# A change to a kernel

A Trainium2 kernel in raw Bass. Each change is traced through the code before it is run; then its result is given, and at the end why.

## The inputs

The reference program's inputs, by name, type and shape:

~~~text
x: float32 [16, 128, 256]
ctx_2048: float32 [16, 128, 256]
L0_attn_wq: float32 [256, 256]
L0_attn_wk: float32 [256, 256]
L0_attn_wv: float32 [256, 256]
L0_attn_wo: float32 [256, 256]
L0_attn_bern_u: float32 [1, 16]
L0_ffn_router_w: float32 [32, 256]
L0_ffn_e_bias: float32 [32]
L0_ffn_W_gate: float32 [32, 256, 128]
L0_ffn_W_up: float32 [32, 256, 128]
L0_ffn_W_down: float32 [32, 128, 256]
L0_ffn_shared_gate: float32 [256, 256]
L0_ffn_shared_up: float32 [256, 256]
L0_ffn_shared_down: float32 [256, 256]
L1_attn_W_key: float32 [64, 256]
L1_attn_W_value: float32 [64, 256]
L1_attn_W_output: float32 [256, 64]
L1_attn_W_shift: float32 [256, 256]
L1_attn_gate: float32 [256]
L1_attn_time_decay: float32 [64]
L1_attn_time_first: float32 [64]
L1_attn_ln_gamma: float32 [256]
L1_attn_ln_beta: float32 [256]
L1_ffn_router_w: float32 [256, 8]
L1_ffn_gate_up_w: float32 [8, 256, 256]
L1_ffn_down_w: float32 [8, 128, 256]
L1_ffn_shared_gate_w: float32 [256, 128]
L1_ffn_shared_up_w: float32 [256, 128]
L1_ffn_shared_down_w: float32 [128, 256]
~~~

## The kernel

This version passes the check below. Parts that the changes do not touch are left out, as marked.

~~~python
from contextlib import ExitStack
import concourse.bass as bass
from concourse import mybir
F32 = mybir.dt.float32
I32 = mybir.dt.int32
U32 = mybir.dt.uint32
ALU = mybir.AluOpType
ACT = mybir.ActivationFunctionType
AX = mybir.AxisListType
NB, T, D = 16, 128, 256
KT = D // 128
EPS = 1e-5
# ... lines 13 to 20 left out
CONST_AT, CONST_COLS = {}, 0
# ... lines 22 to 68 left out
EX1, TOP1, I1 = 8, 2, 128
EXS = EX1 + 1
REGION1 = NB * T + T
TILES1 = NB * TOP1 + EX1 - 1
ROWS1 = EX1 * REGION1 + (EX1 - 1) * T
ROW1 = D + 1
def await_count(eng, sem, count):
    if isinstance(count, int) and count <= 0:
        return
    eng.wait_ge(sem, count)
# ... lines 79 to 86 left out
        self.sem, self.base, self.n = sem, 0, 0
    def did(self, ins):
        ins.then_inc(self.sem, 1)
        self.n += 1
# ... lines 91 to 94 left out
def pipeline(eng, step, head, unroll, last_phase, count=None, per_step=0, total=NB,
             past=0, per_turn=None, begun=0, between=None):
# ... lines 97 to 114 left out
        count.base, count.n = base + turns * n0, 0
# ... lines 116 to 119 left out
def decoder_kernel(nc, A, out):
    with ExitStack() as ctx:
        def keep(name, shape, dt=F32):
            return ctx.enter_context(nc.sbuf_tensor(name, shape, dt))
        def sem(name):
            return ctx.enter_context(nc.semaphore(name))
        bank = ctx.enter_context(nc.psum_tensor("bank", [128, 8, 512], F32))
# ... lines 127 to 130 left out
        rstd = keep("rstd", [128, NB])
# ... lines 132 to 134 left out
        def table(name, rows=128):
            at, width = CONST_AT[name]
            return const[0:rows, at:at + width]
# ... lines 138 to 144 left out
        dve_chain, act_chain = Count(sem("dve_done")), Count(sem("act_done"))
# ... lines 146 to 157 left out
        c_e = keep("c_e", [128, 2, 2, 4, 2 * D])
# ... lines 159 to 161 left out
        c_sq = c_q1[:, 0].rearrange("p o m -> p (o m)")
# ... lines 163 to 169 stand in the diff
            "sT_in_psum", "e_ready", "vT_ready", "pv_done", "inv_ready", "att_ready", "h_ready", "sqc_ready",
# ... lines 171 to 173 left out
        def sb(name, shape, dt=F32):
            return scope.enter_context(nc.sbuf_tensor(name, shape, dt))
# ... lines 176 to 182 left out
        ones = table("ones")
# ... lines 184 to 203 left out
        a_vp = sb("a_vp", [NK0, H0, 32])
# ... lines 205 to 234 left out
        wgu = sb("wgu", [128, EXS, KT, 2 * I0])
# ... lines 236 to 244 left out
        RG = 4
# ... lines 246 to 252 left out
        r_top = sb("r_top", [128, RG, 8])
        r_topi = sb("r_topi", [128, RG, 8], U32)
# ... lines 255 to 284 left out
        slots_zero, y_zero, y_used = sem("slots_zero"), sem("y_zero"), sem("y_used")
# ... lines 286 to 320 left out
        (f_loaded, f_pe, f_h_ready, f_hT_in_psum, f_hT_ready, f_shift_in_psum, f_xs_ready, f_var_ready,
         f_rstd_ready, f_z_ready, f_zT_in_psum, f_zT_ready, f_kv_in_psum, f_k_ready, f_wkvx_ready,
         f_state_ready, f_out_in_psum, f_gate_exp, f_setup) = (sem(x) for x in (
             "f_loaded", "f_pe", "f_h_ready", "f_hT_in_psum", "f_hT_ready", "f_shift_in_psum",
             "f_xs_ready", "f_var_ready", "f_rstd_ready", "f_z_ready", "f_zT_in_psum", "f_zT_ready",
# ... lines 326 to 353 stand in the diff
        o_y = both[:, 0:NB * TOP1 * D].rearrange("p (b k d) -> p b k d", b=NB, k=TOP1)
        l_sig = m_sig[:, :, :].rearrange("p a b -> p (a b)")
        l_hid = [r_t[:, :, :, :].rearrange("p a b c -> p (a b c)"), m_wdn[:, :, :].rearrange("p a b -> p (a b)")]
# ... lines 357 to 362 left out
        xp1_dram = nc.dram_tensor("xp1_dram", (ROWS1, ROW1), F32).ap()
# ... lines 364 to 374 left out
        def stats(dve, count, b, ready=None, way=0):
# ... lines 376 to 379 left out
        def stats_part(dve, count, b, part, ready=None, way=0):
# ... lines 381 to 389 left out
        def pool_rstd(pool, b, done, stats_of=None, ready=None):
            await_count(pool, stats_of or stats_ready, done + b + 1)
# ... lines 392 to 476 left out
        def attn_scalar(act):
            nc.scalar.preload_act_table_set("natural_log_exp_and_others")
            count = act_chain
            def step(n, u, uses):
# ... lines 481 to 492 left out
                if live(n, 0):
# ... lines 494 to 496 left out
                    nc.scalar.copy(a_hT[:, p0], src).then_inc(a_hT_ready, 1)
                    nc.scalar.copy(a_hTk[:, p0, :, 0:SINK], src[:, :, 0:SINK]).then_inc(a_hT_ready, 1)
                    nc.scalar.copy(a_hTk[:, p0, :, SINK:NK0], src[:, :, REC0:T]).then_inc(a_hT_ready, 1)
                if live(n, 3):
                    act.wait_ge(a_s_shifted, n - 2)
                    nc.scalar.activation(a_p[:, p1], a_p[:, p1], ACT.Exp,
                                         scale=HD0 ** -0.5).then_inc(a_p_ready, 1)
                if live(n, 1):
                    act.wait_ge(a_qkv_in_psum, n)
                    await_count(act, a_vp_ready, 2 * (n - VBUF))
                    nc.scalar.copy(a_v[:, (u - 1) % VBUF, :], bank[0:NK0, 2, 0:D]).then_inc(a_v_ready, 1)
                if live(n, 5):
# ... lines 509 to 512 left out
                    nc.scalar.activation(a_inv[:, :], a_inv[:, :], ACT.Exp,
                                         scale=-1.0).then_inc(a_inv_ready, 1)
            pipeline(act, step, 8, 4, 5, count, 1)
        def attn_vector(dve):
            count = dve_chain
            def step(n, u, uses):
# ... lines 519 to 525 left out
                if live(n, 0):
                    dve.wait_ge(rstd_ready, n + 1)
                    await_count(dve, a_hT_in_psum, n - 1)
                    nc.vector.tensor_scalar(a_h[:, p0, :], x_sb[:, n, :], moments[:, n, 0:1],
                                            rstd[:, bass.ds(n, 1)], ALU.subtract, ALU.mult).then_inc(a_h_ready, 1)
# ... lines 531 to 553 left out
                if live(n, 3):
# ... lines 555 to 559 left out
                    nc.vector.tensor_tensor(
                        a_p[:, p1].rearrange("p (b h) k -> p b h k", b=4), s_bank,
                        a_max[:, :].rearrange("p (b h) -> p b h", b=4).unsqueeze(3)
                        .to_broadcast([128, 4, 4, NK0]), ALU.subtract).then_inc(a_s_shifted, 1)
# ... lines 564 to 581 left out
                if live(n, 1):
# ... lines 583 to 587 left out
                    half = HD0 // 2
# ... lines 589 to 593 left out
                    count.did(nc.vector.tensor_tensor(
                        a_cos[:, :].rearrange("p (h c) -> p h c", h=heads), raw,
                        rope_cos.unsqueeze(1).to_broadcast([128, heads, HD0]), ALU.mult))
                    count.sync(dve)
                    nc.vector.tensor_tensor(a_qk[:, p1, :], a_cos[:, :], a_rot[:, :],
                                            ALU.add).then_inc(a_qk_ready, 1)
# ... lines 600 to 606 stand in the diff
                        nc.vector.tensor_tensor(
                            a_vp[:, :, :].rearrange("p (j o) c -> p j o c", o=2)[
# ... lines 609 to 655 left out
        def cross0_tensor(pe, done):
# ... lines 657 to 716 left out
            pe.wait_ge(pad_ready, 3)
            for t in range(NB + 3):
# ... lines 719 to 722 left out
                if t >= 3:
                    pe.wait_ge(S["vT_ready"], 2 * (t - 2))
                    pe.wait_ge(S["e_ready"], HX * (t - 3) + 4)
                    if t == 3:
                        pe.wait_ge(x_ready, done)
# ... lines 728 to 741 left out
        def exps(act, b, c, banks, par, scale):
            for j in range(4):
# ... lines 744 to 746 left out
                nc.scalar.activation(c_e[:, b % 2, par, j, :], bank[:, banks[j], :], ACT.Exp,
                                     scale=scale).then_inc(cross["e_ready"], 1)
# ... lines 749 to 752 left out
        def inverse(act):
            act_chain.sync(act)
            nc.scalar.activation(c_inv[:, :], c_inv[:, :], ACT.Exp, scale=-1.0).then_inc(cross["inv_ready"], 1)
        def cross0_scalar(act):
            S = cross
            for t in range(NB + 4):
                if t >= 4:
                    inverse_log(act, t - 4, 0)
                if 1 <= t <= NB:
                    act.wait_ge(S["mT_in_psum"], t)
                    await_count(act, S["q1_ready"], t - 1)
# ... lines 764 to 769 stand in the diff
        def attend(dve, b, c, pv, done):
            dve.wait_ge(cross["inv_ready"], c + 1)
            await_count(dve, x_ready, done + b)
            nc.vector.tensor_tensor(c_att[:, :], bank[:, pv, 0:D], c_inv[:, :],
                                    ALU.mult).then_inc(cross["att_ready"], 1)
        def cross0_vector(dve, done):
            S, count = cross, dve_chain
            def row_max(t, par, j):
                dve.wait_ge(S["s_in_psum"], HX * t + 4 * par + j + 1)
                if par == 0 and j == 0:
                    dve.wait_ge(pad_ready, 3)
                    await_count(dve, S["mT_in_psum"], t - 1)
                at = parity_rows(par, j)
# ... lines 783 to 786 left out
            for t in range(NB + 4):
                b = t - 4
                for par in range(2):
                    for j in range(4):
# ... lines 791 to 794 left out
                        if b >= 0 and par == 1 and j < 3:
                            if j == 0:
                                dve.wait_ge(x_ready, done + b + 1)
# ... lines 798 to 813 left out
        def cross0_prepare(pool, b):
# ... lines 815 to 819 left out
            for par in range(2):
                nc.gpsimd.tensor_scalar(
                    c_k[:, b % 4, par, :], c_ctx[:, b % 2, :], table("parity")[:, par:par + 1],
                    table("one_row")[:, par:par + 1], ALU.mult, ALU.add).then_inc(S["k_ready"], 1)
# ... lines 824 to 836 left out
        def cross0_gpsimd(pool, rdone):
            S = cross
            for t in range(NB + 5):
                if 1 <= t <= NB:
# ... lines 841 to 843 left out
                    nc.gpsimd.tensor_tensor(
                        c_q1[:, (t - 1) % 2].rearrange("p o m -> p (o m)"),
                        c_qm[:, (t - 1) % 2].rearrange("p o m -> p (o m)"), c_mx[:, :],
                        ALU.subtract).then_inc(S["q1_ready"], 1)
# ... lines 848 to 886 left out
        def cross1_tensor(pe, done):
            S = cross
            def scores_T(t, par):
# ... lines 890 to 893 left out
                for half in range(2):
                    for j in range(4):
# ... lines 896 to 906 left out
                        mm = nc.tensor.matmul(
                            bank[:, ring1(t, 5 * par + j), half * D:half * D + D],
                            head_rows(c_kn[:, b % 2, half * 128:half * 128 + 128], j),
                            head_rows(c_qn[:, b % 2, par, :], j), start=True, stop=True,
                            tile_position=(32 * j, 0))
                        if half == 1:
                            mm.then_inc(S["sT_in_psum"], 1)
            pe.wait_ge(f_xs_ready, NB)
            pe.wait_ge(f_wkvx_ready, NB)
# ... lines 916 to 922 stand in the diff
                    scores_T(t, 0)
                if t < NB:
# ... lines 925 to 927 left out
                    nc.tensor.matmul(bank[:, ring1(t, 4), :], table("group_ones"), c_sq[:, :],
                                     start=True, stop=True).then_inc(S["ss_in_psum"], 1)
                if 3 <= t < NB + 3:
                    pe.wait_ge(S["vT_ready"], 2 * (NB + t - 2))
                    pe.wait_ge(S["e_ready"], HX * (NB + t - 3) + 4)
                    if t == 3:
                        pe.wait_ge(x_ready, done)
# ... lines 935 to 963 stand in the diff
                    act.wait_ge(S["ss_ready"], t)
# ... lines 965 to 967 left out
                if 1 <= t <= NB:
                    count.sync(act)
                    nc.scalar.activation(c_ss[:, :], c_ss[:, :], ACT.Exp,
                                         scale=-0.5).then_inc(S["inv_norm"], 1)
# ... lines 972 to 975 left out
                if 7 <= t < NB + 7:
# ... lines 977 to 989 stand in the diff
                    await_count(dve, S["unit_ready"], 3 * (t - 1))
                    nc.vector.tensor_scalar(
                        c_h[:, t % 2, :], x_sb[:, t, :], moments[:, t, 0:1], rstd[:, t:t + 1],
                        ALU.subtract, ALU.mult).then_inc(S["h_ready"], 1)
# ... lines 994 to 997 left out
                if 1 <= t <= NB:
# ... lines 999 to 1003 left out
                    for par in range(2):
                        nc.vector.scalar_tensor_tensor(
                            c_qn[:, p1, par, :], c_h[:, p1, :], table("parity")[:, par:par + 1],
# ... lines 1007 to 1011 left out
                                            ALU.max).then_inc(S["ss_ready"], 1)
# ... lines 1013 to 1037 stand in the diff
                    nc.gpsimd.tensor_copy(rows1[:, :, :, D], table("back_to1").rearrange("p (b k) -> p b k", k=TOP1)
                                          ).then_inc(back_to_ready, 1)
# ... lines 1040 to 1049 left out
                    residual(pool, t - 4, NB + t - 4)
                if 2 <= t < NB + 2:
# ... lines 1052 to 1061 stand in the diff
                    load_context(sp, t, NB + t, (cross["unit_ready"], 3 * (t - 1)))
                if t >= 1:
                    load_contextT(sp, t - 1, NB + t - 1)
        def shared_tensor(pe, done):
            def step(n, u, uses):
# ... lines 1067 to 1094 left out
                if live(n, 2):
                    pe.wait_ge(m_hidT_ready, n - 1)
                    await_count(pe, x_ready, done + n - 2)
# ... lines 1098 to 1105 left out
                    nc.tensor.matmul(rank, table("before"), r_chosen[:, :, :], start=True, stop=False)
# ... lines 1107 to 1116 left out
        def shared_scalar(act, done):
            def step(n, u, uses):
                if live(n, 1):
                    act.wait_ge(m_gu_in_psum, n)
                    await_count(act, m_hid_ready, n - 2)
                    nc.scalar.activation(m_sig[:, (u - 1) % 2, :], bank[:, SGU[(u - 1) % 2], 0:SH0],
                                         ACT.Sigmoid).then_inc(m_sig_ready, 1)
# ... lines 1124 to 1134 left out
                if live(n, 0):
                    act.wait_ge(m_logit_in_psum, n + 1)
                    await_count(act, r_taken, uses(RG, RG))
                    nc.scalar.activation(r_score[:, u % RG, :], bank[:, 1, 0:EX0],
                                         ACT.Sigmoid).then_inc(m_s_ready, 1)
# ... lines 1140 to 1142 left out
        def shared_vector(dve, done):
# ... lines 1144 to 1227 left out
            def step(n, u, uses):
                nonlocal experts
                if live(n, 0):
                    dve.wait_ge(rstd_ready, done + n + 1)
                    nc.vector.tensor_scalar(
                        rows[:, n, 0:D], x_sb[:, n, :], moments[:, n, 0:1],
                        rstd[:, bass.ds(n, 1)], ALU.subtract, ALU.mult).then_inc(m_h_ready, 1)
# ... lines 1235 to 1256 left out
            seq(nc.vector.memset(r_seen[:, :], 0.0))
# ... lines 1258 to 1264 stand in the diff
                    pool.wait_ge(m_slot_ready, b // RG + 1)
                    pool.wait_ge(m_h_ready, b + RG)
                for k in range(TOP0):
                    pool.indirect_dma_start(
                        out=xp_dram, out_offset=bass.IndirectOffsetOnAxis(ap=m_slot[:, b, k:k + 1], axis=0),
# ... lines 1270 to 1303 left out
        def expert_scalar(act):
            def step(n, u, uses):
# ... lines 1306 to 1310 left out
                if live(n, 2, EX0):
                    act.wait_ge(d_hidT_in_psum, n - 1)
                    await_count(act, d_y_in_psum, n - 3)
                    nc.scalar.copy(d_hidT[:, u % 2, :], bank[:, 2, 0:CAP]).then_inc(d_hidT_ready, 1)
                if live(n, 1, EX0):
                    act.wait_ge(d_gu_in_psum, n)
                    await_count(act, d_hid_ready, n - 1)
                    nc.scalar.activation(d_sig[:, :], bank[0:CAP, GU[(u - 1) % 2], 0:I0],
                                         ACT.Sigmoid).then_inc(d_sig_ready, 1)
# ... lines 1320 to 1432 left out
        def shift_scalar(act, done):
            count = act_chain
            def step(n, u, uses):
                p0, p1 = u % 2, (u - 1) % 2
                if live(n, 4):
# ... lines 1438 to 1440 left out
                    count.did(nc.scalar.activation(e, bank[0:NS, KV[p0], 0:T], ACT.Exp, bias=f_bias[:, 2:3],
                                                   scale=-1.0))
# ... lines 1443 to 1453 left out
                if live(n, 1):
# ... lines 1455 to 1457 left out
                    half = T // 2
                    nc.scalar.copy(f_hT[:, p1, :, 0:half], src[:, :, half:T]).then_inc(f_hT_ready, 1)
                    nc.scalar.copy(f_hT[:, p1, :, half:T], src[:, :, 0:half]).then_inc(f_hT_ready, 1)
            nc.scalar.preload_act_table_set("natural_log_exp_and_others")
            act.wait_ge(x_ready, done)
# ... lines 1463 to 1470 left out
            nc.scalar.activation(gate, gate, ACT.Exp, scale=-1.0).then_inc(f_gate_exp, 1)
# ... lines 1472 to 1474 left out
        def shift_vector(dve, done, rdone):
            count = dve_chain
            def step(n, u, uses):
                p0, p1 = u % 2, (u - 1) % 2
                if live(n, 3):
                    dve.wait_ge(f_rstd_ready, n - 2)
                    await_count(dve, f_zT_in_psum, n - 3)
                    nc.vector.tensor_scalar(
                        f_z[:, :], f_xs[:, p1, :], f_mom[:, p1, 0:1], f_rstd[:, p1:p1 + 1],
                        ALU.subtract, ALU.mult).then_inc(f_z_ready, 1)
                if live(n, 1):
                    dve.wait_ge(collect_rstd, n)
                    await_count(dve, f_hT_in_psum, n - 2)
                    nc.vector.tensor_scalar(
                        f_h[:, p1, :], x_sb[:, n - 1, :], moments[:, n - 1, 0:1],
                        rstd[:, bass.ds(n - 1, 1)], ALU.subtract, ALU.mult).then_inc(f_h_ready, 1)
# ... lines 1491 to 1524 left out
                if live(n, 5) and not live(n, 0):
                    dve.wait_ge(x_ready, done + n - 4)
                    stats(dve, count, n - 5)
                if live(n, 0):
                    dve.wait_ge(y_in[u % GB], 16 * uses(0, GB))
                    beside = live(n, 5)
                    for k in range(TOP0):
# ... lines 1532 to 1539 left out
                        if beside and k < 3:
                            if k == 0:
                                dve.wait_ge(x_ready, done + n - 4)
# ... lines 1543 to 1573 left out
                    pool_rstd(pool, n, 0, collect_stats, collect_rstd)
# ... lines 1575 to 1581 stand in the diff
        def route_logits(pe, r):
            pe.wait_ge(l_hT_ready, r + 1)
            for t in range(KT):
                mm = nc.tensor.matmul(bank[:, 3, D:D + EX1], l_hT[:, t, r, :], l_wr[:, t, :],
                                      start=(t == 0), stop=(t == KT - 1))
# ... lines 1587 to 1609 stand in the diff
            pe.wait_ge(l_hid_ready, g + 1)
            for q in range(2 * g, 2 * g + 2):
                await_count(pe, x_ready, done + 2 * (q - 1))
                for i in range(2):
                    b = 2 * (q % 2) + i
                    mm = nc.tensor.matmul(bank[:, (2, 5)[q % 2], i * D:i * D + D], l_hid[g % 2][:, b * T:b * T + T],
                                          wdn[:, EX1, :], start=True, stop=True)
                mm.then_inc(l_out_in_psum, 1)
        def keep_hT(act, r):
            act.wait_ge(l_hT_in_psum, r + 1)
            nc.scalar.copy(l_hT[:, :, r, :], bank[:, 3, 0:D].rearrange("p (t c) -> p t c", t=KT)
# ... lines 1621 to 1640 stand in the diff
            nc.vector.tensor_scalar(l_h[:, r % 2, :], x_sb[:, r, :], moments[:, r, 0:1], rstd[:, r:r + 1],
# ... lines 1642 to 1696 stand in the diff
            count.did(nc.vector.tensor_reduce(l_all[:, :], l_chosen[:, :, :].rearrange("p b e -> p e b"), AX.X,
# ... lines 1698 to 1707 stand in the diff
            else:
                ins.then_inc(l_seen_ready, 1)
        def shared_hidden(dve, g):
# ... lines 1711 to 1719 stand in the diff
            nc.vector.tensor_tensor(x_sb[:, 2 * q:2 * q + 2, :].rearrange("p b d -> p (b d)"), bank[:, (2, 5)[q % 2], :],
                                    x_sb[:, 2 * q:2 * q + 2, :].rearrange("p b d -> p (b d)"),
                                    ALU.add).then_inc(x_ready, 2)
        def plan_vector(dve):
            count = dve_chain
            tt, stt = nc.vector.tensor_tensor, nc.vector.scalar_tensor_tensor
# ... lines 1726 to 1734 stand in the diff
            seq(nc.vector.tensor_tensor_scan(l_tiles[:, 1, :], ones[:, 0:EX1], l_tiles[:, 0, :], 0.0,
                                             ALU.mult, ALU.add))
            seq(tt(l_past[:, :, :], table("tile").unsqueeze(2).to_broadcast([128, TILES1, EX1]),
                   l_tiles[:, 1, :].unsqueeze(1).to_broadcast([128, TILES1, EX1]), ALU.is_ge))
            seq(nc.vector.tensor_reduce(l_of[:, 0, :], l_past[:, :, :], AX.X, ALU.add))
            nc.vector.tensor_copy(l_expert[:, :], l_of[:, 0, :]).then_inc(l_plan_ready, 1)
            seq(tt(l_past[:, :, :], l_past[:, :, :],
                   l_tiles[:, 0, :].unsqueeze(1).to_broadcast([128, TILES1, EX1]), ALU.mult))
            seq(nc.vector.tensor_reduce(l_of[:, 1, :], l_past[:, :, :], AX.X, ALU.add))
            seq(stt(l_of[:, 1, :], l_of[:, 1, :], -float(T), table("tile_row"), ALU.mult, ALU.add))
# ... lines 1745 to 1751 stand in the diff
                    expert[n] = pe.value_load(l_expert[0:1, n:n + 1], min_val=0, max_val=EX1)
# ... lines 1753 to 1782 left out
        def tile_scalar(act):
            for n in range(TILES1 + 3):
# ... lines 1785 to 1790 left out
                if live(n, 1, TILES1):
                    act.wait_ge(d_gu_in_psum, c)
                    act.wait_ge(d_hid_ready, c - 2)
                    nc.scalar.activation(t_sig[:, (c - 1) % 2, :], bank[:, 6 + (c - 1) % 2, 0:I1],
                                         ACT.Sigmoid).then_inc(d_sig_ready, 1)
# ... lines 1796 to 1825 left out
        def combine_vector(dve, done):
            dve.wait_ge(x_ready, done)
            for q in range(NB // 2):
                dve.wait_ge(ring_in[q], 32 * EX0 // RING + 16)
                for k in range(TOP1):
                    if k:
                        dve_chain.sync(dve)
                    ins = nc.vector.tensor_tensor(x_sb[:, 2 * q:2 * q + 2, :], o_y[:, 2 * q:2 * q + 2, k, :],
                                                  x_sb[:, 2 * q:2 * q + 2, :], ALU.add)
                    if k < TOP1 - 1:
# ... lines 1836 to 1842 stand in the diff
                    out=xp1_dram, out_offset=bass.IndirectOffsetOnAxis(ap=l_slot[:, b, k:k + 1], axis=0),
                    in_=rows1[:, b, k, :], in_offset=None, bounds_check=ROWS1 - 1,
                    oob_is_err=False).then_inc(l_sent, 16)
        def tile_gpsimd(pool):
            for n in range(TILES1):
# ... lines 1848 to 1851 left out
                pool.indirect_dma_start(
                    out=back1_dram, out_offset=bass.IndirectOffsetOnAxis(ap=t_to[:, n % YBUF:n % YBUF + 1], axis=0),
# ... lines 1854 to 1867 stand in the diff
                sp.wait_ge(d_to_ready, c - XBUF + 1)
                first = sp.value_load(l_row[0:1, n:n + 1], min_val=0, max_val=ROWS1 - T)
                sp.dma_start(d_x[:, c % XBUF, 0:ROW1],
                             xp1_dram[bass.ds(first, T), :]).then_inc(d_x_in[c % XBUF], 16)
# ... lines 1872 to 1884 left out
        def load_router_inputs(sp):
            for t, name in ((m_wr, "routerT"), (m_wgu, "shared_guT"), (m_wdn, "shared_downT")):
# ... lines 1887 to 1900 stand in the diff
        def load_back(sp, b):
# ... lines 1902 to 1907 left out
        def load_shift_inputs(sp):
# ... lines 1909 to 1911 left out
            sp.dma_start(f_gate[:, 0, :], A["gate"].to_broadcast([128, D])).then_inc(f_loaded, 16)
# ... lines 1913 to 1945 left out
        def _(pool):
            nc.gpsimd.memset(minus_half[:, :], -0.5).then_inc(const_ready, 1)
            nc.gpsimd.memset(zero_eps[:, 0:1], 0.0).then_inc(const_ready, 1)
# ... lines 1949 to 1955 stand in the diff
            pool.wait_ge(pad_ready, 3)
# ... lines 1957 to 1967 left out
        def _(sp):
# ... lines 1969 to 1972 left out
                sp.dma_start(t, A[name].rearrange("(t p) o -> p t o", p=128)).then_inc(w_loaded, 16)
# ... lines 1974 to 1979 stand in the diff
            expert_sync(sp)
# ... lines 1981 to 1983 left out
            sp.dma_start(l_wr[:, :, :], A["router1"].rearrange("(t p) o -> p t o", p=128)
                         ).then_inc(l_loaded, 16)
            for t in range(KT):
                sp.dma_start(wgu[:, 0:EX1, t, :],
                             A["gate_up"][:, t * 128:(t + 1) * 128, :].rearrange("e p i -> p e i")
                             ).then_inc(l_loaded, 16)
            sp.dma_start(wgu[:, EX1], A["shared1_gu"].rearrange("(t p) i -> p t i", p=128)
                         ).then_inc(l_loaded, 16)
            sp.dma_start(wdn[:, 0:EX1, :], A["down"].rearrange("e p o -> p e o")).then_inc(l_loaded, 16)
            sp.dma_start(wdn[:, EX1, :], A["shared1_down"]).then_inc(l_loaded, 16)
# ... lines 1994 to 2036 left out
~~~

## The check

Each version is built for the chip and then run in the instruction-level simulator with its race detector on. The run must end, and the outputs must be finite and agree with the reference within bounds. A version can fail by a data race, a semaphore race, a deadlock, NaN or inf, wrong values, a read of memory that it has not written, or a refusal by the build. The simulator fills memory that was never written with NaN and refuses most reads of bytes that still belong to an earlier tile.

## Change 1, to the kernel above

~~~diff
--- before.py
+++ after.py
@@ -163,7 +163,7 @@
         c_ss = c_q1[:, 1].rearrange("p o m -> p (o m)")
         c_qn = c_k[:, 2:4]
         c_kn = c_k[:, 1]
-        pad_ready = sem("pad_ready")
+        pad_ready, a_vp_zero = sem("pad_ready"), sem("a_vp_zero")
         cross = {k: [sem(f"c_{k}{i}") for i in range(m)] for k, m in (("ctx_in", 2), ("vT_in", 2))}
         cross |= {k: sem(f"c_{k}") for k in (
             "k_ready", "qm_ready", "s_in_psum", "max_ready", "mT_in_psum", "mx_ready", "q1_ready",
@@ -326,28 +326,28 @@
              "f_kv_in_psum", "f_k_ready", "f_wkvx_ready", "f_state_ready", "f_out_in_psum", "f_gate_exp",
              "f_setup"))
         l_wr = sb("l_wr", [128, KT, EX1])
+        LG = 2
         XT, HIDT = (3, 4), (5, 2)
-        l_ranks = bank[:, 3, D + 32:D + 32 + RG * EX1].rearrange("p (b e) -> p b e", e=EX1)
+        l_ranks = bank[:, 3, D + 32:D + 32 + LG * EX1].rearrange("p (b e) -> p b e", e=EX1)
         l_totals = bank[:, 3, D + 16:D + 16 + EX1]
         l_h = m_hc
         l_hT = h_all[:, :, :].rearrange("p (t b) c -> p t (b c)", t=KT).rearrange("p t (b c) -> p t b c", b=NB)
         spare = c_max[:, :, :, :, :].rearrange("p a b c d -> p (a b c d)")
-        l_logit = spare[:, 0:64].rearrange("p (a b c) -> p a b c", a=2, b=RG)
-        l_prob = spare[:, 64:72].rearrange("p (b c) -> p b c", b=RG)
-        l_scale = spare[:, 72:80].rearrange("p (b c) -> p b c", b=RG)
-        l_pick = spare[:, 88:96].rearrange("p (b c) -> p b c", b=RG)
-        l_rank = spare[:, 96:104].rearrange("p (b c) -> p b c", b=RG)
+        l_logit = spare[:, 0:16 * LG].rearrange("p (a b c) -> p a b c", a=2, b=LG)
+        l_prob = spare[:, 64:64 + 2 * LG].rearrange("p (b c) -> p b c", b=LG)
+        l_scale = spare[:, 72:72 + 2 * LG].rearrange("p (b c) -> p b c", b=LG)
+        l_pick = spare[:, 88:88 + 2 * LG].rearrange("p (b c) -> p b c", b=LG)
+        l_rank = spare[:, 96:96 + 2 * LG].rearrange("p (b c) -> p b c", b=LG)
         l_tiles = spare[:, 104:120].rearrange("p (a b) -> p a b", a=2)
-        l_hot = spare[:, 128:192].rearrange("p (a b c) -> p a b c", a=RG, b=TOP1)
-        l_t = spare[:, 192:256].rearrange("p (a b c) -> p a b c", a=RG, b=TOP1)
+        l_hot = spare[:, 128:128 + 16 * LG].rearrange("p (a b c) -> p a b c", a=LG, b=TOP1)
+        l_t = spare[:, 192:192 + 16 * LG].rearrange("p (a b c) -> p a b c", a=LG, b=TOP1)
         l_over = spare[:, 256:384].rearrange("p (a b) -> p a b", a=EX1)
         l_past = spare[:, 384:696].rearrange("p (a b) -> p a b", a=TILES1)
         l_of = spare[:, 696:774].rearrange("p (a b) -> p a b", a=2)
-        l_chosen = spare[:, 774:806].rearrange("p (a b) -> p a b", a=RG)
+        l_chosen = spare[:, 774:774 + 8 * LG].rearrange("p (a b) -> p a b", a=LG)
         l_seen = sb("l_seen", [128, EX1])
         l_all = sb("l_all", [128, EX1])
         l_slot = sb("l_slot", [128, NB, TOP1], U32)
-        l_fill = sb("l_fill", [128, EX1], I32)
         l_expert = sb("l_expert", [128, TILES1], I32)
         l_row = sb("l_row", [128, TILES1], I32)
         rows1 = both[:, 0:NB * TOP1 * ROW1].rearrange("p (b k d) -> p b k d", b=NB, k=TOP1)
@@ -600,7 +600,7 @@
                 if live(n, 4):
                     count.sync(dve)
                     await_count(dve, a_o_in_psum, n - 4)
-                    dve.wait_ge(pad_ready, 1)
+                    dve.wait_ge(a_vp_zero, 1)
                     for odd in range(2):
                         pick = [x.rearrange("p (j o c) -> p j o c", o=2, c=HD0)[:, :, odd, :]
                                 for x in (a_add[:, :], a_v[:, u % VBUF, :])]
@@ -764,6 +764,8 @@
                     nc.scalar.copy(c_mx[:, :], bank[:, ring0(t - 1, 16), :]).then_inc(S["mx_ready"], 1)
                 if t >= 4:
                     inverse(act)
+                if t == 2:
+                    act.wait_ge(slots_zero, 16 * 9)
                 if 2 <= t < NB + 2:
                     for par in range(2):
                         exps(act, t - 2, t - 2, [ring0(t, 4 + 8 * par + j) for j in range(4)], par, DX ** -0.5)
@@ -916,7 +918,7 @@
             pe.wait_ge(f_hT_ready, 2 * NB)
             pe.wait_ge(f_zT_ready, NB)
             pe.wait_ge(l_loaded, 16 * 6)
-            for t in range(NB + 12):
+            for t in range(NB + 9):
                 if 7 <= t < NB + 7:
                     turn_rows(pe, t - 7)
                 if 2 <= t < NB + 2:
@@ -935,29 +937,32 @@
                     pe.wait_ge(S["att_ready"], NB + t - 3)
                     weigh(pe, t - 3, 0, 0, 4)
                     weigh(pe, t - 3, 0, 1, 4)
-                if t >= NB + 3 and (t - NB - 3) % 2 == 0 and t < NB + 11:
-                    shared_gate_up(pe, (t - NB - 3) // 2)
+                if t == NB + 3:
+                    shared_gate_up(pe, 0)
                 if 7 <= t < NB + 7:
                     route_logits(pe, t - 7)
+                if t == NB + 6:
+                    shared_gate_up(pe, 1)
                 if 2 <= t < NB + 2:
                     scores_T(t, 1)
-                if t >= 12 and t % RG == 0 and t < NB + 12:
-                    rank_rows(pe, t // RG - 3)
+                if chosen_at(t, 8):
+                    rank_rows(pe, (t - 8) // LG - 1)
                 if 3 <= t < NB + 3:
                     pe.wait_ge(S["e_ready"], HX * (NB + t - 3) + 8)
                     weigh(pe, t - 3, 1, 0, 4)
                     weigh(pe, t - 3, 1, 1, 4).then_inc(S["pv_done"], 1)
-                if t == NB + 9:
-                    count_rows(pe)
-                if t >= NB + 4 and (t - NB - 4) % 2 == 0:
-                    shared_down(pe, (t - NB - 4) // 2, done + NB)
+            count_rows(pe)
+            for g in range(NB // RG):
+                shared_down(pe, g, done + NB)
+                if g + 2 < NB // RG:
+                    shared_gate_up(pe, g + 2)
         def cross1_scalar(act):
             S, count = cross, act_chain
-            for t in range(NB + 11):
+            for t in range(NB + 9):
                 if t == NB + 4:
                     nc.scalar.preload_act_table(ACT.Sigmoid)
-                if t >= 12 and t % RG == 0:
-                    pick_probs(act, t // RG - 3)
+                if chosen_at(t, 8):
+                    pick_probs(act, (t - 8) // LG - 1)
                 if 4 <= t < NB + 4:
                     inverse_log(act, NB + t - 4, 4)
                 if 1 <= t <= NB:
@@ -977,13 +982,15 @@
                     keep_logits(act, t - 7)
                 if 2 <= t < NB + 2:
                     exps(act, t - 2, NB + t - 2, [ring1(t, 5 + j) for j in range(4)], 1, 5.0)
-                if t >= NB + 4 and (t - NB - 4) % 2 == 0:
-                    shared_sigmoid(act, (t - NB - 4) // 2)
+                if t in (NB + 4, NB + 7):
+                    shared_sigmoid(act, (t - NB - 4) // 3)
+            for g in range(2, NB // RG):
+                shared_sigmoid(act, g)
         def cross1_vector(dve, done, rdone):
             S, count = cross, dve_chain
             count.did(nc.vector.memset(l_seen[:, :], 0.0))
             count.sync(dve)
-            for t in range(NB + 13):
+            for t in range(NB + LG + 8):
                 b = t - 4 if t < NB + 4 else -1
                 if t < NB:
                     dve.wait_ge(rstd_ready, rdone + t + 1)
@@ -1013,25 +1020,24 @@
                 if b >= 0:
                     dve.wait_ge(x_ready, done + b + 1)
                     stats(dve, count, b)
-                if 13 <= t:
-                    weighted_rows(dve, t - 13)
-                if t >= 11 and t % RG == 3 and t < NB + 11:
-                    top_picks(dve, t // RG - 2)
-                if t >= 12 and t % RG == 0 and t < NB + 12:
-                    row_scales(dve, t // RG - 3)
-                    row_slots(dve, t // RG - 3)
-                if t >= NB + 4 and (t - NB - 4) % 2 == 0 and t < NB + 12:
-                    shared_hidden(dve, (t - NB - 4) // 2)
-                if t >= NB + 5 and (t - NB - 5) % 2 == 0 and t < NB + 11:
-                    shared_add(dve, t - NB - 5)
-                    shared_add(dve, t - NB - 4)
-                if t == NB + 9:
-                    plan_vector(dve)
-            for q in range(NB // 2 - 2, NB // 2):
-                shared_add(dve, q)
+                if chosen_at(t, 7):
+                    top_picks(dve, (t - 7) // LG - 1)
+                if chosen_at(t, 8):
+                    row_scales(dve, (t - 8) // LG - 1)
+                    row_slots(dve, (t - 8) // LG - 1)
+                if t >= LG + 8:
+                    weighted_rows(dve, t - LG - 8)
+                if t in (NB + 4, NB + 7):
+                    shared_hidden(dve, (t - NB - 4) // 3)
+            plan_vector(dve)
+            for g in range(NB // RG):
+                shared_add(dve, 2 * g)
+                shared_add(dve, 2 * g + 1)
+                if g + 2 < NB // RG:
+                    shared_hidden(dve, g + 2)
         def cross1_gpsimd(pool, rdone):
             S = cross
-            for t in range(NB + 14):
+            for t in range(NB + LG + 9):
                 if t == 2:
                     pool.wait_ge(y_used, NB)
                     pool.wait_ge(rows_sent, 16 * NB * TOP0)
@@ -1052,10 +1058,11 @@
                     weights_padded(pool, t - 2, NB + t - 2)
                 if 5 <= t < NB + 5:
                     pool_rstd(pool, t - 5, rdone + NB)
-                if t == 13:
+                if t == LG + 9:
                     pool.wait_ge(back_to_ready, 2)
-                if 14 <= t < NB + 14:
-                    send_rows(pool, t - 14)
+                    pool.wait_ge(slots_zero, 16 * 14)
+                if t >= LG + 9:
+                    send_rows(pool, t - LG - 9)
         def cross1_sync(sp):
             for t in range(NB + 1):
                 if t < NB:
@@ -1258,7 +1265,7 @@
             for n in range(NB + RG):
                 step(n, n, buffer_uses(n))
         def dispatch_gpsimd(pool):
-            pool.wait_ge(slots_zero, 16 * 6)
+            pool.wait_ge(slots_zero, 16 * 14)
             pool.wait_ge(back_to_ready, 1)
             for b in range(NB):
                 if b % RG == 0:
@@ -1575,7 +1582,7 @@
         def turn_rows(pe, r):
             pe.wait_ge(l_h_ready, r + 1)
             await_count(pe, l_logit_ready, r)
-            await_count(pe, l_slot_ready, (r - 2) // RG)
+            await_count(pe, l_slot_ready, (r - 2) // LG)
             for t in range(KT):
                 mm = nc.tensor.transpose(bank[:, 3, t * T:(t + 1) * T], l_h[:, r % 2, t * 128:(t + 1) * 128], ident)
             mm.then_inc(l_hT_in_psum, 1)
@@ -1587,23 +1594,23 @@
             mm.then_inc(l_logit_in_psum, 1)
         def rank_rows(pe, g):
             pe.wait_ge(l_hot_ready, g + 1)
-            pe.wait_ge(l_logit_ready, min(RG * g + 6, NB))
+            pe.wait_ge(l_logit_ready, min(LG * g + LG + 2, NB))
             nc.tensor.matmul(l_ranks, table("before"), l_chosen[:, :, :], start=True, stop=False)
-            for b in range(RG - 1):
-                nc.tensor.matmul(l_ranks[:, b + 1:RG, :], ones,
-                                 l_chosen[:, b:b + 1, :].to_broadcast([128, RG - 1 - b, EX1]),
+            for b in range(LG - 1):
+                nc.tensor.matmul(l_ranks[:, b + 1:LG, :], ones,
+                                 l_chosen[:, b:b + 1, :].to_broadcast([128, LG - 1 - b, EX1]),
                                  start=False, stop=False)
-            nc.tensor.matmul(l_ranks, ones, l_seen[:, :].unsqueeze(1).to_broadcast([128, RG, EX1]),
+            nc.tensor.matmul(l_ranks, ones, l_seen[:, :].unsqueeze(1).to_broadcast([128, LG, EX1]),
                              start=False, stop=True).then_inc(l_rank_in_psum, 1)
         def count_rows(pe):
             pe.wait_ge(l_seen_ready, 1)
             nc.tensor.matmul(l_totals, ones, l_seen[:, :], start=True, stop=True).then_inc(l_rank_in_psum, 1)
         def shared_gate_up(pe, g):
             pe.wait_ge(l_hT_ready, RG * g + RG)
-            await_count(pe, l_hid_ready, g)
+            await_count(pe, l_hid_ready, g - 1)
             for half in range(2):
                 for t in range(KT):
-                    mm = nc.tensor.matmul(bank[:, half, :], wgu[:, EX1, t, half * I1:half * I1 + I1],
+                    mm = nc.tensor.matmul(bank[:, 6 * (g % 2) + half, :], wgu[:, EX1, t, half * I1:half * I1 + I1],
                                           l_hT[:, t, RG * g:RG * g + RG, :], start=(t == 0), stop=(t == KT - 1))
             mm.then_inc(l_gu_in_psum, 1)
         def shared_down(pe, g, done):
@@ -1621,20 +1628,24 @@
                            ).then_inc(l_hT_ready, 1)
         def keep_logits(act, r):
             act.wait_ge(l_logit_in_psum, r + 1)
-            await_count(act, l_hot_ready, r // RG - 1)
-            nc.scalar.copy(l_logit[:, r // RG % 2, r % RG, :], bank[:, 3, D:D + EX1]).then_inc(l_logit_ready, 1)
+            await_count(act, l_hot_ready, r // LG - 1)
+            nc.scalar.copy(l_logit[:, r // LG % 2, r % LG, :], bank[:, 3, D:D + EX1]).then_inc(l_logit_ready, 1)
+        def exp_probs(g):
+            return LG * g + LG + 8 < NB + 4
+        def chosen_at(t, lag):
+            return t >= LG + lag and (t - LG - lag) % LG == 0 and t < NB + lag
         def pick_probs(act, g):
             act.wait_ge(l_top_ready, g + 1)
             await_count(act, l_scale_ready, g)
-            if g < 2:
-                nc.scalar.activation(l_prob[:, :, :], r_top[:, :, 0:TOP1], ACT.Exp, scale=-1.0
+            if exp_probs(g):
+                nc.scalar.activation(l_prob[:, :, :], r_top[:, 0:LG, 0:TOP1], ACT.Exp, scale=-1.0
                                      ).then_inc(l_prob_ready, 1)
             else:
-                nc.scalar.activation(l_prob[:, :, :], r_top[:, :, 0:TOP1], ACT.Sigmoid).then_inc(l_prob_ready, 1)
+                nc.scalar.activation(l_prob[:, :, :], r_top[:, 0:LG, 0:TOP1], ACT.Sigmoid).then_inc(l_prob_ready, 1)
         def shared_sigmoid(act, g):
             act.wait_ge(l_gu_in_psum, g + 1)
             await_count(act, l_hid_ready, g)
-            nc.scalar.activation(l_sig[:, :], bank[:, 0, :], ACT.Sigmoid).then_inc(l_sig_ready, 1)
+            nc.scalar.activation(l_sig[:, :], bank[:, 6 * (g % 2), :], ACT.Sigmoid).then_inc(l_sig_ready, 1)
         def row_norm(dve, r, rdone):
             dve.wait_ge(rstd_ready, rdone + r + 1)
             await_count(dve, l_hT_in_psum, r - 1)
@@ -1642,55 +1653,55 @@
                                     ALU.subtract, ALU.mult).then_inc(l_h_ready, 1)
         def top_picks(dve, g):
             count = dve_chain
-            dve.wait_ge(l_logit_ready, RG * g + RG)
+            dve.wait_ge(l_logit_ready, LG * g + LG)
             await_count(dve, l_prob_ready, g)
             logit = l_logit[:, g % 2]
-            for b in range(RG):
+            for b in range(LG):
                 ins = nc.vector.max(r_top[:, b, :], logit[:, b, :])
-                if b < RG - 1:
+                if b < LG - 1:
                     count.did(ins)
             ins.then_inc(l_top_ready, 1)
             count.sync(dve)
             dve.wait_ge(l_top_ready, g + 1)
-            for b in range(RG):
+            for b in range(LG):
                 if b == 0:
                     hold(dve)
                 count.did(nc.vector.max_index(r_topi[:, b, :], r_top[:, b, :], logit[:, b, :]))
             count.sync(dve)
-            count.did(nc.vector.tensor_copy(l_pick[:, :, :], r_topi[:, :, 0:TOP1]))
+            count.did(nc.vector.tensor_copy(l_pick[:, :, :], r_topi[:, 0:LG, 0:TOP1]))
             count.sync(dve)
             await_count(dve, l_rank_in_psum, g)
             count.did(nc.vector.tensor_tensor(
-                l_hot[:, :, :, :], table("iota32")[:, 0:EX1].unsqueeze(1).unsqueeze(2).to_broadcast([128, RG, TOP1, EX1]),
-                l_pick[:, :, :].unsqueeze(3).to_broadcast([128, RG, TOP1, EX1]), ALU.is_equal))
+                l_hot[:, :, :, :], table("iota32")[:, 0:EX1].unsqueeze(1).unsqueeze(2).to_broadcast([128, LG, TOP1, EX1]),
+                l_pick[:, :, :].unsqueeze(3).to_broadcast([128, LG, TOP1, EX1]), ALU.is_equal))
             count.sync(dve)
             nc.vector.tensor_tensor(l_chosen[:, :, :], l_hot[:, :, 0, :], l_hot[:, :, 1, :],
                                     ALU.add).then_inc(l_hot_ready, 1)
         def row_scales(dve, g):
-            count, b0 = dve_chain, RG * g
+            count, b0 = dve_chain, LG * g
             dve.wait_ge(l_prob_ready, g + 1)
-            if g < 2:
+            if exp_probs(g):
                 count.did(nc.vector.tensor_scalar(l_prob[:, :, :], l_prob[:, :, :], 1.0, None, ALU.add))
                 count.sync(dve)
                 count.did(nc.vector.reciprocal(l_prob[:, :, :], l_prob[:, :, :]))
                 count.sync(dve)
-            await_count(dve, l_row_ready, TOP1 * RG * g)
+            await_count(dve, l_row_ready, TOP1 * LG * g)
             nc.vector.tensor_tensor(
-                l_scale[:, :, :], l_prob[:, :, :], rstd[:, b0:b0 + RG].unsqueeze(2).to_broadcast([128, RG, TOP1]),
+                l_scale[:, :, :], l_prob[:, :, :], rstd[:, b0:b0 + LG].unsqueeze(2).to_broadcast([128, LG, TOP1]),
                 ALU.mult).then_inc(l_scale_ready, 1)
         def weighted_rows(dve, b):
-            dve.wait_ge(l_scale_ready, b // RG + 1)
+            dve.wait_ge(l_scale_ready, b // LG + 1)
             if b == 0:
                 dve.wait_ge(back_to_ready, 2)
             for k in range(TOP1):
                 nc.vector.tensor_scalar(rows1[:, b, k, 0:D], x_sb[:, b, :], moments[:, b, 0:1],
-                                        l_scale[:, b % RG, k:k + 1], ALU.subtract,
+                                        l_scale[:, b % LG, k:k + 1], ALU.subtract,
                                         ALU.mult).then_inc(l_row_ready, 1)
         def row_slots(dve, g):
             count = dve_chain
             dve.wait_ge(l_rank_in_psum, g + 1)
             count.did(nc.vector.tensor_tensor(
-                l_t[:, :, :, :], l_hot[:, :, :, :], l_ranks.unsqueeze(2).to_broadcast([128, RG, TOP1, EX1]),
+                l_t[:, :, :, :], l_hot[:, :, :, :], l_ranks.unsqueeze(2).to_broadcast([128, LG, TOP1, EX1]),
                 ALU.mult))
             count.sync(dve)
             count.did(nc.vector.tensor_reduce(l_rank[:, :, :], l_t[:, :, :, :], AX.X, ALU.add))
@@ -1698,10 +1709,10 @@
                                               ALU.add))
             count.sync(dve)
             nc.vector.scalar_tensor_tensor(
-                l_slot[:, RG * g:RG * g + RG, :], l_pick[:, :, :], float(REGION1), l_rank[:, :, :],
+                l_slot[:, LG * g:LG * g + LG, :], l_pick[:, :, :], float(REGION1), l_rank[:, :, :],
                 ALU.mult, ALU.add).then_inc(l_slot_ready, 1)
             ins = nc.vector.tensor_tensor(l_seen[:, :], l_seen[:, :], l_all[:, :], ALU.add)
-            if RG * g + RG < NB:
+            if LG * g + LG < NB:
                 count.did(ins)
                 count.sync(dve)
                 dve.wait_ge(l_slot_ready, g + 1)
@@ -1711,9 +1722,9 @@
             count = dve_chain
             dve.wait_ge(l_sig_ready, g + 1)
             await_count(dve, l_out_in_psum, 2 * (g - 1))
-            count.did(nc.vector.tensor_tensor(l_sig[:, :], bank[:, 0, :], l_sig[:, :], ALU.mult))
+            count.did(nc.vector.tensor_tensor(l_sig[:, :], bank[:, 6 * (g % 2), :], l_sig[:, :], ALU.mult))
             count.sync(dve)
-            nc.vector.tensor_tensor(l_hid[g % 2], bank[:, 1, :], l_sig[:, :], ALU.mult).then_inc(l_hid_ready, 1)
+            nc.vector.tensor_tensor(l_hid[g % 2], bank[:, 6 * (g % 2) + 1, :], l_sig[:, :], ALU.mult).then_inc(l_hid_ready, 1)
         def shared_add(dve, q):
             dve.wait_ge(l_out_in_psum, q + 1)
             dve.wait_ge(l_row_ready, TOP1 * (2 * q + 2))
@@ -1726,9 +1737,7 @@
             def seq(ins):
                 count.did(ins)
                 count.sync(dve)
-            dve.wait_ge(l_rank_in_psum, NB // RG + 1)
-            stt(l_fill[:, :], table("iota32")[:, 0:EX1], float(REGION1), l_totals, ALU.mult, ALU.add
-                ).then_inc(l_plan_ready, 1)
+            dve.wait_ge(l_rank_in_psum, NB // LG + 1)
             seq(tt(l_over[:, :, :], l_totals.unsqueeze(2).to_broadcast([128, EX1, NB]),
                    table("tile_row")[:, 0:NB].unsqueeze(1).to_broadcast([128, EX1, NB]), ALU.is_gt))
             seq(nc.vector.tensor_reduce(l_tiles[:, 0, :], l_over[:, :, :], AX.X, ALU.add))
@@ -1745,7 +1754,7 @@
             stt(l_row[:, :], l_of[:, 0, :], float(REGION1), l_of[:, 1, :], ALU.mult, ALU.add
                 ).then_inc(l_plan_ready, 1)
         def tile_tensor(pe):
-            pe.wait_ge(l_plan_ready, 2)
+            pe.wait_ge(l_plan_ready, 1)
             expert = {}
             def chosen(n):
                 if n < TILES1:
@@ -1836,7 +1845,7 @@
                         dve_chain.did(ins)
                 ins.then_inc(x_ready, 2)
         def send_rows(pool, b):
-            pool.wait_ge(l_slot_ready, b // RG + 1)
+            pool.wait_ge(l_slot_ready, b // LG + 1)
             for k in range(TOP1):
                 pool.wait_ge(l_row_ready, TOP1 * b + k + 1)
                 pool.indirect_dma_start(
@@ -1854,14 +1863,8 @@
                     in_=t_y[:, n % YBUF, :], in_offset=None, bounds_check=TOP1 * NB * T - 1,
                     oob_is_err=False).then_inc(t_sent[n % 4], 16)
         def moe1_sync(sp):
-            sp.wait_ge(l_plan_ready, 1)
-            for e in range(EX1):
-                first = sp.value_load(l_fill[0:1, e:e + 1], min_val=0, max_val=EX1 * REGION1)
-                sp.dma_start(xp1_dram[bass.ds(first, T), :],
-                             xp1_dram[EX1 * REGION1:EX1 * REGION1 + T, :]).then_inc(l_loaded, 16)
-            sp.wait_ge(l_loaded, 16 * (6 + EX1))
             sp.wait_ge(l_sent, 16 * NB * TOP1)
-            sp.wait_ge(l_plan_ready, 3)
+            sp.wait_ge(l_plan_ready, 2)
             for n in range(TILES1):
                 c = EX0 + n
                 sp.wait_ge(d_xT_in_psum, c - XBUF + 1)
@@ -1887,14 +1890,20 @@
                 sp.dma_start(t[:, :, :], A[name].rearrange("(t p) o -> p t o", p=128)
                              ).then_inc(m_w_loaded, 16)
             sp.dma_start(m_bias[:, :], A["e_bias"].to_broadcast([128, EX0])).then_inc(m_w_loaded, 16)
+        def zero_regions(sp):
+            sp.wait_ge(pad_ready, 1)
+            flat = xp1_dram[:, :].rearrange("r d -> (r d)").rearrange("(p n) -> p n", p=128)
+            zero = c_e[:, 0].rearrange("p a b c -> p (a b c)")
+            for at in range(0, ROWS1 * ROW1 // 128, 4096):
+                width = min(4096, ROWS1 * ROW1 // 128 - at)
+                sp.dma_start(flat[:, at:at + width], zero[:, 0:width]).then_inc(slots_zero, 16)
         def zero_slots(sp):
             sp.wait_ge(y_zero, 1)
+            sp.wait_ge(slots_zero, 16 * 9)
             zero = g_y[:, :, :, :].rearrange("p b k d -> p (b k d)")
             for i in range(5):
                 sp.dma_start(xp_dram[i * 512:(i + 1) * 512, :].rearrange("(p r) d -> p (r d)", p=128),
                              zero[:, 0:4 * ROW]).then_inc(slots_zero, 16)
-            sp.dma_start(xp1_dram[EX1 * REGION1:ROWS1, :].rearrange("(p r) d -> p (r d)", p=128),
-                         zero[:, 0:(EX1 - 1) * ROW1]).then_inc(slots_zero, 16)
         def zero_back(sp, b):
             sp.dma_start(back_dram[b * 512:(b + 1) * 512, :].rearrange("(p r) d -> p (r d)", p=128),
                          g_y[:, b % GB].rearrange("p k d -> p (k d)")).then_inc(back_zero, 16)
@@ -1949,7 +1958,8 @@
             nc.gpsimd.memset(zero_eps[:, 1:2], EPS).then_inc(const_ready, 1)
             pool.wait_ge(const_ready, 3)
             attn_gpsimd(pool)
-            nc.gpsimd.memset(a_vp[:, :, :], 0.0).then_inc(pad_ready, 1)
+            nc.gpsimd.memset(a_vp[:, :, :], 0.0).then_inc(a_vp_zero, 1)
+            nc.gpsimd.memset(c_e[:, 0], 0.0).then_inc(pad_ready, 1)
             nc.gpsimd.memset(c_vT[:, :, :, :, :], 0.0).then_inc(pad_ready, 1)
             pool.wait_ge(pad_ready, 2)
             nc.gpsimd.memset(c_max[:, :, :, :, :], 0.0).then_inc(pad_ready, 1)
@@ -1974,6 +1984,7 @@
             sp.dma_start(bern[:, 0, :], A["bern_u"].to_broadcast([NK0, H0])).then_inc(w_loaded, 16)
             for q in range(1, 4):
                 load_x(sp, q)
+            zero_regions(sp)
             cross0_sync(sp)
             for e in range(RING):
                 load_expert(sp, e, e)
~~~

### Trace

1. The diff in order.
 - `a_vp_zero`: a new semaphore. `LG = 2` resizes `l_logit`, `l_prob`, `l_scale`, `l_pick`, `l_rank`, `l_hot`, `l_t`, `l_chosen`, `l_ranks`; `l_fill` is dropped.
 - `attn_vector` waits on `a_vp_zero`; `cross0_scalar` waits `slots_zero` at t == 2.
 - `cross1_tensor`, `cross1_scalar`, `cross1_vector`, `cross1_gpsimd`: new loop lengths, `chosen_at` gates, the shared expert partly moved after the loops.
 - `dispatch_gpsimd` waits `16 * 14`. `turn_rows`, `rank_rows`, `keep_logits`, `pick_probs`, `top_picks`, `row_scales`, `weighted_rows`, `row_slots`, `send_rows` go from RG to LG.
 - `shared_gate_up`, `shared_sigmoid`, `shared_hidden` alternate banks 0/1 and 6/7.
 - `plan_vector`, `tile_tensor`, `moe1_sync` lose the fill; `l_plan_ready` counts drop by one.
 - `zero_regions` is new; `zero_slots` waits for it; the Pool memsets change.

2. Zeroing count. REGION1 = 16*128 + 128 = 2176, and ROWS1 = 8*2176 + 7*128 = 18304. Columns per partition are 18304*257/128 = 143*257 = 36751. Steps of 4096 give 8 full pieces and one of 3983, so 9 DMAs, matching `16 * 9`. The source `c_e[:, 0]` has 2*4*512 = 4096 columns. `zero_slots` adds 5, giving the `16 * 14` awaited.

3. Could those waits be met by the wrong increments? `zero_slots` waits for 144 before it issues its five DMAs, so the value 144 can only come from the first nine. The Trainium skill's DMA page says that only the full count shows that all data has landed, and each wait here asks for the full count.

4. Who writes `c_e[:, 0]` before the DMA reads it? `nc.gpsimd.memset(c_e[:, 0], 0.0).then_inc(pad_ready, 1)` comes first among the `pad_ready` increments, and `zero_regions` waits for 1. Who overwrites it? `exps` at t = 2 with b = 0, behind `act.wait_ge(slots_zero, 16 * 9)`. The total of `pad_ready` stays 3 (c_e, c_vT, c_max). The wait for `a_vp` moves with its memset to `a_vp_zero`, so that value is still ordered.

5. Does SP stall something when it waits for `pad_ready`? The wait stands after `load_x(sp, q)` for q = 1 to 3 and before `cross0_sync`. The c_e memset follows `attn_gpsimd`, just as the former first increment did. The printed lines show no attention input loaded later by SP.

6. Removed fill. The rows past each expert's count used to be filled from the zero rows at `EX1 * REGION1`. All of `xp1_dram` is now zeroed instead, and `send_rows` is preceded by `pool.wait_ge(slots_zero, 16 * 14)`. `l_plan_ready` now has two increments, `l_expert` then `l_row`; PE waits 1 and SP waits 2. These agree.

7. Group schedule. Row r's logits are made at t = r + 7. With LG = 2, group g holds rows 2g and 2g + 1, complete at t = 2g + 8. `top_picks(dve, (t - 7) // LG - 1)` gives g = 0 at t = 9 and g = 7 at t = 23. `row_scales` and `row_slots` use lag 8: g = 0 at t = 10, g = 7 at t = 24. `exp_probs` uses `LG * g + LG + 8`, the same t. Eight groups are needed for NB = 16.

8. Does the gate let all eight pass? The code is `t >= LG + lag and (t - LG - lag) % LG == 0 and t < NB + lag`.
 - Lag 7: t from 9, odd, t < 23. Passing values are 9, 11, 13, 15, 17, 19, 21, so g = 0 to 6. t = 23 is refused.
 - Lag 8: t from 10, even, t < 24. Passing values are 10, 12, 14, 16, 18, 20, 22, so g = 0 to 6. t = 24 is refused.
 The old gates compare so: `t >= 11 and t % RG == 3 and t < NB + 11` gave t = 11, 15, 19, 23, all four groups. Its upper limit lay well past the last group. The new limit cuts the last one off. The PE loop `range(NB + 9)` ends at t = 24, which is just where group 7 would have fallen, so the loop length does not supply it elsewhere.

9. Is group 7 handled after the loops? After the PE loop come `count_rows`, `shared_down` and `shared_gate_up`; after the ACT loop only `shared_sigmoid`; after the DVE loop `plan_vector`, `shared_add` and `shared_hidden`. No call makes group 7's picks, probabilities, ranks, scales or slots.

10. What waits for it? On DVE, `weighted_rows(dve, t - LG - 8)` runs for t = 10 to 25, b = 0 to 15. It begins with `dve.wait_ge(l_scale_ready, b // LG + 1)`.
 - b = 0: waits 1, given at t = 10 just before.
 - b = 7, t = 17: waits 4; group 3's scales come at t = 16, so it is met.
 - b = 13, t = 23: waits 7; group 6's scales come at t = 22, so it is met.
 - b = 14, t = 24: waits 8. Increments of `l_scale_ready` come from `row_scales` alone, one per group, seven in all. The eighth would come from DVE itself at t = 24, and its gate is false.
 DVE stops there for good.

11. Others behind it. `l_seen_ready` is incremented only where `LG * g + LG < NB` is false, thus at g = 7, so `pe.wait_ge(l_seen_ready, 1)` in `count_rows` is never met. `plan_vector`'s `l_rank_in_psum` wait for 9 could see at most 7 + 1. `send_rows` for b = 14 waits `l_slot_ready` 8, and SP waits `l_sent` for all 32 sends. Every engine is held.

12. Does something break earlier? The `turn_rows` wait `(r - 2) // LG` at r = 15 is 6; group 5's slots are made at DVE t = 20, before PE's t = 22, so it passes. `rank_rows(6)` at t = 22 waits for min(16, 16) logits; row 15's logits are issued earlier in that same step and copied by ACT before it needs anything from PE, so it passes. `keep_logits` at r = 15 waits `l_hot_ready` 6, given at DVE t = 19.

13. Banks 6/7 in `shared_gate_up(pe, 1)` at t = NB + 6 = 22: are older readers finished? Attention reads end at t = 19 on ACT and DVE, and PE at t = 22 has already waited for `l_hT_ready` and `l_logit_ready` increments that those engines issue later. The exact `ring1` banks are left out, but that order covers any bank. `shared_sigmoid` and `shared_hidden` for g = 1 read 6 and 7, matching.

14. Weighing: the counts of zeroing and the bank moves hold in the printed lines. The upper bound in `chosen_at` drops the eighth group on every schedule, and DVE then waits for an increment that no instruction makes. The forecast is a hang in cross1 at `weighted_rows` for b = 14.

Verdict before the run: it deadlocks (chance of passing: 3 in 100).

### Result

The version deadlocked.

~~~text
DeadlockException: Deadlock detected!
simulate(): machine quiescent with 21 timeline(s) still parked — deadlock:
  core 0 I-12998: parked on SemWait { wait: SyncWait { sync_type: semaphore, id: 244, ant_name: Some("l_scale_ready"), wait_mode: sem_ge_imm, wait_value: Some(8), wait_reg: None }, receive_overhead_ns: 7 }
  core 0 I-14806: parked on SemWait { wait: SyncWait { sync_type: semaphore, id: 248, ant_name: Some("l_slot_ready"), wait_mode: sem_ge_imm, wait_value: Some(8), wait_reg: None }, receive_overhead_ns: 8 }
  core 0 I-15449: parked on SemWait { wait: SyncWait { sync_type: semaphore, id: 251, ant_name: Some("l_sent"), wait_mode: sem_ge_imm, wait_value: Some(512), wait_reg: None }, receive_overhead_ns: 0 }
[cut]
~~~

## Trying a fix

Steps 8 and 10 found it: `l_scale_ready` parked at 8 is `weighted_rows` for b = 14, and `l_slot_ready` 8 and `l_sent` 512 are step 11's waits. The message is cut there. The limit in `chosen_at` must admit t = NB + lag, for all its callers.

~~~diff
--- before.py
+++ after.py
@@ -1634,5 +1634,5 @@
             return LG * g + LG + 8 < NB + 4
         def chosen_at(t, lag):
-            return t >= LG + lag and (t - LG - lag) % LG == 0 and t < NB + lag
+            return t >= LG + lag and (t - LG - lag) % LG == 0 and t <= NB + lag
         def pick_probs(act, g):
             act.wait_ge(l_top_ready, g + 1)
~~~

Lag 7 now admits t = 23 and lag 8 admits t = 24, so group 7 runs inside every loop, before `weighted_rows` for b = 14. `l_seen_ready` then comes, and `l_rank_in_psum` reaches 8 + 1 = 9. No ninth group passes. The risk is what the hang hid: the shared expert's banks after the loops, and the tiles reading the newly zeroed `xp1_dram`. The printed counts there agree. Chance of passing: 85 in 100.

The patched version passed the check.

The run confirms that all eight groups pass and that no further fault stops this check; the patched version was not run on a chip. The patch cures the fault: the missing eighth increments now exist, and no wait is lowered. It gives up nothing of the change, since groups of two, zeroed regions and alternating banks stay. `t < NB + LG + lag` in `chosen_at` would admit the same trips.

## Why change 1 failed

The rule comes from the code: a wait must have enough increments. The old limits `NB + 11` and `NB + 12` lay one group period past the last trips, 23 and 24, and so protected them. The Trainium skill's page on debugging hangs lists unsatisfiable semaphore waits as a cause of hangs, so a chip would hang as well (not run).

The trace in hindsight. Steps 8 to 10 decided it, and they hold.

Step 12 is false in "copied by ACT before it needs anything from PE": `keep_logits` itself waits for `l_logit_in_psum` 16 from PE, which is harmless because that matmul precedes `rank_rows`.

Step 13 is false in "increments that those engines issue later": `l_hT_ready` and `l_logit_ready` come from ACT copies only. DVE is reached through waits such as the one in `turn_rows` at r = 15 for `l_slot_ready` 6, given at DVE t = 20.

Step 13 also rested on left-out attention lines, and step 5 on left-out loads. The patched version keeps those hunks, so its pass settles both doubts for the simulator.

To carry over. When a change regroups a loop's work behind a new gate, list the gate's passing trips to the last one and compare the increments they make, together with any made outside the gate, with the highest count any consumer awaits.
